# A change to a kernel

A Trainium2 kernel in raw Bass. Each change is traced through the code before it is run; then its result is given, and at the end why.

## The inputs

From the reference program:

~~~python
kernel_name = 'mk_sandwich_d2_jaxref_r8_a6b464'
~~~

The reference program's inputs, by name, type and shape:

~~~text
L0_attn_x: float32 [8, 256, 256]
L0_attn_Wq: float32 [256, 256]
L0_attn_Wk: float32 [256, 256]
L0_attn_Wv: float32 [256, 256]
L0_attn_Wo: float32 [256, 256]
L0_ffn_Wr: float32 [64, 256]
L0_ffn_router_bias: float32 [64]
L0_ffn_affinity: float32 [64, 4]
L0_ffn_te_W1: float32 [128, 256]
L0_ffn_te_b1: float32 [128]
L0_ffn_te_W2: float32 [4, 128]
L0_ffn_te_b2: float32 [4]
L0_ffn_Wg: float32 [64, 256, 64]
L0_ffn_Wu: float32 [64, 256, 64]
L0_ffn_Wd: float32 [64, 64, 256]
L0_ffn_Sg: float32 [2, 256, 256]
L0_ffn_Su: float32 [2, 256, 256]
L0_ffn_Sd: float32 [2, 256, 256]
L1_attn_Wq: float32 [128, 256]
L1_attn_Wk: float32 [128, 256]
L1_attn_Wv: float32 [256, 256]
L1_attn_Wog: float32 [256, 256]
L1_attn_Wig: float32 [8, 256]
L1_attn_big: float32 [8]
L1_attn_Wfg: float32 [8, 256]
L1_attn_bfg: float32 [8]
L1_attn_gamma: float32 [8, 32]
L1_attn_Wout: float32 [256, 256]
L1_ffn_w_gate: float32 [256, 1024]
L1_ffn_w_up: float32 [256, 1024]
L1_ffn_w_down: float32 [1024, 256]
~~~

## The kernel

This version passes the check below. Parts that the changes do not touch are left out, as marked.

~~~python
from contextlib import ExitStack
import numpy as np
import concourse.bass as bass
from concourse import mybir
ALU = mybir.AluOpType
ACT = mybir.ActivationFunctionType
AXX = mybir.AxisListType.X
F32 = mybir.dt.float32
F32R = mybir.dt.float32r
BF16 = mybir.dt.bfloat16
F16 = mybir.dt.float16
U32 = mybir.dt.uint32
P = 128
NB, T, D = 8, 256, 256
# ... lines 15 to 21 left out
E, FE, TOPK, ND = 64, 64, 4, 4
# ... lines 23 to 44 left out
def build(nc, io, out):
    ctx = ExitStack()
    with ctx:
# ... lines 48 to 51 left out
        SS = ctx.enter_context(nc.psum_tensor("S", [P, 2048], F32))
        S = [SS[:, i * 512:(i + 1) * 512] for i in range(4)]
        TT = ctx.enter_context(nc.psum_tensor("T", [P, 1024], F32))
# ... lines 55 to 65 left out
        rowid = sb("rowid", [P, NT, TOPK])
        iotah = sb("iotah", [P, P, TOPK], F16)
        topk16 = sb("topk16", [P, TOPK, NT], F16)
# ... lines 69 to 71 left out
        slots = sb("slots", [P, NT, TOPK], U32)
        wtop = sb("wtop", [P, NT, TOPK])
# ... lines 74 to 192 left out
        row = view([P, NT, TOPK])
        row_sum = view([P, NT, TOPK])
        row_hi = view([P, NT, TOPK], F16)
        row_lo = view([P, NT, TOPK], F16)
        at_lo, at_hi = ([view([P, 4, XB * TOPK], F16).rearrange("p i (x k) -> p i x k", k=TOPK) for _ in range(2)]
# ... lines 198 to 237 left out
        tiny = view([P, 1])
        gcol = view([P, 2, H1])
        dec = [view([P, 384]) for _ in range(2)] + [dec2]
        wt = [view([P, 384]) for _ in range(4)] + [lg_all[:].rearrange("p i e -> p (i e)")[:, i * 384:(i + 1) * 384]
                                                   for i in range(2)]
        sqT = view([P, KC, T])
        rT = view([P, KC, T])
        hT = view([P, KC, T])
        xn4 = view([P, 2, D])
        og = view([P, KC, T])
        late3 = view([P, TOPK, D])
        early3 = xn_all[:, 10:10 + TOPK, :]
        sum3 = xn_all[:, 10 + TOPK:12 + TOPK, :]
        def gathered(b, t, k):
            if b == 1:
                return gat1[:, t, k, :]
            return (early3, late3)[t][:, k, :] if b % 2 else gat[:, t, k, :]
        def sums(b):
            return sum1 if b == 1 else sum3 if b % 2 else sum0
        down_rows = (raw[:, :, 2 * KC * P:BW], lg_all[:].rearrange("p i e -> p (i e)").rearrange("p (n d) -> p n d", d=D))
        h1T = sb("h1T", [P, NB])
        tl = sb("tl", [NB, ND])
        tm = sb("tm", [NB, 1])
        td = sb("td", [NB, ND])
        names = """x_in x_more w_qk w_a w_te w_raw0 w_raw1 w_raw2 w_raw3 w_ffn w_c pool_c const_done
            ln_mv ln_rs
            a_xn a_xt a_xtc a_qk a_q a_k a_vps a_v a_sc a_mx a_nmx a_nmt a_nmh a_nm a_st a_exp a_cut a_pv a_zn a_ztc a_y
            a_wh a_wl a_xtl a_ztl a_yr a_xn2 a_x2t a_x2c a_xall a_xlo a_xm a_lg a_lgc
            t_mm t_vec t_act r_sub r_exp r_hot r_mask r_tot r_used r_ebc r_ebT r_eb r_w
            f_g f_u f_sg f_h f_hh f_hl f_wh f_wl f_blk f_rows
            x_st r_zero r_oh r_im r_inv sh_o0 sh_o1 e_xt e_xc e_gu e_sg e_h e_dn e_y e_w0 e_w1 e_w2 e_w3 e_x0 e_x1 e_x2 e_x3
            e_o0 e_o1 e_o2 e_o3 m_in m_in1 m_add
            c_xn c_xt c_xtc c_qk c_q c_k c_vog c_v c_eo c_gt c_tanh c_ef c_ls c_gates c_gT c_gcol c_em
            c_sd c_sc c_dec c_w c_pv c_sq c_hr c_ho c_y c_xn4 c_scan c_gmr c_emr c_ss c_d2 c_ad c_x4t c_xhi c_xall c_ones c_const
            d_g d_u d_sg d_h d_abs d_cmp d_hs d_dn d_half d_x w_down o_out
            turn_t c_oe c_ol c_den cha""".split()
        s = {n: sem(n) for n in names}
# ... lines 275 to 283 stand in the diff
        def hold(eng, name):
            eng.sem_inc(s[name], 1)
        def pair_weights(i):
            n = i % WRING
            return raw[:, n, :] if n < RING else more_weights[n - RING]
        def pair_loaded(i):
            n = i % WRING
            return (s[f"e_w{n}"], 0) if n < RING else (s[f"w_raw{n - RING}"], 16)
        def head_pairs(w):
            return w.rearrange("p c (n r e) -> p (c n) r e", r=2, e=HD0)
        def head_rows(w):
            return w.rearrange("p c (n e) -> p (c n) e", e=HD0)
        def twice(w):
            return head_rows(w).unsqueeze(2).to_broadcast([P, KC * H0, 2, HD0])
        def turned_banks(b, u):
            return 0 if b == NB - 1 and u % 2 else 2
        QK = (S[0], T1)
        def halves(bank):
            return bank[:].rearrange("p (a b) -> p a b", b=T)
        def bc(ap, shape):
            return ap.to_broadcast(shape)
        @block.sync
        def _(sp):
            rows = io["x"].rearrange("(n p) d -> p n d", p=P)
            sp.dma_start(x_sb[:, 0:2, :], rows[:, 0:2, :]).then_inc(s["x_in"], 16)
            for dst, name in ((wq0, "wq0"), (wk0, "wk0")):
                sp.dma_start(dst, io[name]).then_inc(s["w_qk"], 16)
            sp.wait_ge(s["x_in"], 16)
            sp.dma_start(x_sb[:, 2:NT, :], rows[:, 2:NT, :]).then_inc(s["x_more"], 16)
            for dst, name in ((wv0, "wv0"), (wo0, "wo0"), (wr, "wr")):
                sp.dma_start(dst, io[name]).then_inc(s["w_a"], 16)
            for dst, name in ((te1[:], "te1"), (te_b1[:], "te_b1"), (te2[:], "te2"), (aff[:], "aff")):
                sp.dma_start(dst, io[name]).then_inc(s["w_te"], 16)
            sp.dma_start(te_b2[:], io["te_b2"].partition_broadcast(NB)).then_inc(s["w_te"], 16)
            sp.dma_start(rbias[:], io["rbias"].partition_broadcast(P)).then_inc(s["w_te"], 16)
            for dst, name in ((wq1, "wq1"), (wk1, "wk1"), (wv1, "wv1"), (wog1, "wog1"), (wo1, "wo1"),
                              (wgates, "wgates"), (big, "big"), (bfg, "bfg")):
# ... lines 321 to 372 left out
        def _(pool):
            ch = Chain(pool, s["pool_c"])
            def ln_event(event, cp, n=2):
                pool.wait_ge(s["ln_mv"], event + 1)
                cp(pool.tensor_scalar(veps[:, 0:n], mv[:, 0:n, 1], LN_EPS, None, ALU.add))
                pool.tensor_tensor(rstd[:, 0:n], veps[:, 0:n], mhalf[:, 0:n], ALU.pow).then_inc(s["ln_rs"], 1)
# ... lines 379 to 394 left out
            cp = ch
# ... lines 396 to 406 left out
            ln_event(next(e), cp)
# ... lines 408 to 412 left out
            pool.iota(rowid[:], [[P, NT], [0, TOPK]], base=-NT * P, channel_multiplier=1, allow_small_or_imprecise_dtypes=True)
# ... lines 414 to 428 left out
            for i in range(-2, NB + 2):
# ... lines 430 to 432 left out
                for u in range(8):
                    if 0 <= i < NB:
                        causal(i, u)
                    if 0 <= i - 1 < NB and u in (3, 4):
                        ln_event(next(e), cp)
                if 0 <= i + 3 < NB:
                    ln_event(next(e), cp)
# ... lines 440 to 459 left out
            def gather_rows(b, places):
                if b == 2:
                    pool.wait_ge(s["m_add"], 1)
                elif b > 3:
                    pool.wait_ge(s["m_add"], 2 * b - 3)
                for n in places:
                    t, k = n // TOPK, n % TOPK
                    pool.indirect_dma_start(gathered(b, t, k), None, yd[:],
                                            bass.IndirectOffsetOnAxis(ap=slots[:, 2 * b + t, k:k + 1], axis=0)
                                            ).then_inc(s["m_in1" if b % 2 else "m_in"], 16)
            def shared_row(b):
                if b == 2:
                    pool.wait_ge(s["m_add"], 2)
                elif b > 3:
                    pool.wait_ge(s["m_add"], 2 * b - 2)
                if b % 2 == 0:
                    for k in range(2):
                        pool.wait_ge(s[f"sh_o{k}"], 16 * (b // 2 + 1))
                pool.dma_start(sums(b), shd[b * T:(b + 1) * T, :].rearrange("(t p) d -> p t d", p=P)
                               ).then_inc(s["m_in1" if b % 2 else "m_in"], 16)
            def gathers(b):
                if b == 0:
                    shared_row(b)
                gather_rows(b, range(2 * TOPK))
                if b:
                    shared_row(b)
            def bound_parts(b, cp):
                pool.wait_ge(s["c_scan"], b + 1)
                if b:
                    pool.wait_ge(s["c_emr"], b)
                cp(pool.tensor_copy(gM[0:H1, :], gm))
                pool.tensor_tensor(gM[32:32 + H1, :], gm, gM[0:H1, :], ALU.subtract).then_inc(s["c_gmr"], 1)
            pool.wait_ge(s["r_w"], 1)
            gathers(0)
            pool.wait_ge(s["e_y"], XPAIR)
            shared_row(1)
            gather_rows(1, (0, 1, 2, 3))
            pool.wait_ge(s["f_hl"], NPASS * NU * NJ)
            pool.memset(tiny, HEAD_EPS ** 1.5)
            pool.memset(ones32, 1.0).then_inc(s["c_ones"], 1)
            ln_event(ln_at["moe", 0], cp)
            gather_rows(1, (4, 5))
            ln_event(ln_at["in", 0], cp)
            gather_rows(1, (6, 7))
            gathers(2)
# ... lines 505 to 512 stand in the diff
                if b == 0:
# ... lines 514 to 519 stand in the diff
                if more:
                    gather_rows(b + 3, (2, 3))
                ln_event(ln_at["res", b - 1], cp)
                if more:
                    gather_rows(b + 3, (4,))
                if b + 2 < NB:
                    ln_event(ln_at["moe", b + 2], cp)
# ... lines 527 to 533 stand in the diff
            ln_event(ln_at["res", NB - 1], cp)
            for k in range(2 * NUNIT - 1):
                ln_event(base + k, cp, 4 if k == 2 * NUNIT - 4 else 2)
        @block.scalar
        def _(act):
            def input_copy(b):
                act.wait_ge(s["a_xt"], b + 1)
                act.activation(xn_p[:, 0], halves(O), ACT.Copy).then_inc(s["a_xtc"], 1)
            def query_copies(b, g):
                act.wait_ge(s["a_qk"], 4 * b + g + 1)
                act.activation(qh0, O[:, 0:T], ACT.Copy)
                act.activation(kh0[:, b % 2, g, :], O[:, T:2 * T], ACT.Copy).then_inc(s["a_q"], 1)
            def maxima_copy(b):
                act.wait_ge(s["a_nmt"], b + 1)
                act.activation(nmh, Z[:, 0:T], ACT.Copy).then_inc(s["a_nmh"], 1)
            def exponentials(b, u):
                n = 8 * b + u
                act.wait_ge(s["a_st"], n + 1)
                if n >= 6:
                    act.wait_ge(s["a_pv"], (n - 6) // 4 + 1)
                at = 512 * turned_banks(b, u)
                act.activation(pt[n % 6], SS[:, at:at + 1024].rearrange("p (r x) -> p r x", r=2)[:, :, 0:384], ACT.Exp
                               ).then_inc(s["a_exp"], 1)
            def output_copy(b, c):
                act.wait_ge(s["a_zn"], 2 * b + c + 1)
                act.activation(z_p[:, 0, c, :], zf, ACT.Copy).then_inc(s["a_ztc"], 1)
            def next_input_copies(b):
                act.wait_ge(s["a_x2t"], b + 1)
                if b:
                    act.wait_ge(s["a_xm"], b)
                act.activation(xn2T, halves(O), ACT.Copy).then_inc(s["a_x2c"], 1)
                act.activation(xr[:, 0, :, b * T:(b + 1) * T], halves(O), ACT.Copy).then_inc(s["a_xall"], 1)
            def attention(i):
                now, nxt, prev = 0 <= i < NB, 0 <= i + 1 < NB, 0 <= i - 1 < NB
                if now:
                    maxima_copy(i)
                if nxt:
                    query_copies(i + 1, 1)
# ... lines 572 to 681 left out
            def gate_functions(b):
                act.wait_ge(s["c_gt"], b + 1)
                act.activation(gi, T1[0:H1, 0:T], ACT.Tanh, bias=big15, scale=1.0 / CAP)
                act.activation(gf, T1[32:32 + H1, 0:T], ACT.Tanh, bias=bfg15, scale=1.0 / CAP).then_inc(s["c_tanh"], 1)
                act.preload_act_table_set("natural_log_exp_and_others")
                act.wait_ge(s["c_tanh"], b + 1)
                act.activation(gf, gf, ACT.Exp, scale=-CAP).then_inc(s["c_ef"], 1)
                act.wait_ge(s["c_ef"], b + 1)
                act.activation(gls, gf, ACT.Ln, bias=1.0).then_inc(s["c_ls"], 1)
            def query_copies1(b, g):
                act.wait_ge(s["c_qk"], b * 2 + g + 1)
                act.activation(q1[:, 0, g, :], QK[g][:, 0:T], ACT.Copy)
                act.activation(k1[:, 0, g, :], QK[g][:, T:2 * T], ACT.Copy, scale=0.25).then_inc(s["c_q"], 1)
            def value_copies1(b):
                act.wait_ge(s["c_vog"], b + 1)
                act.activation(v1.rearrange("p t h e -> p (t h e)"), S[2][:], ACT.Copy).then_inc(s["c_v"], 1)
                act.activation(og, halves(S[3]), ACT.Exp, scale=-1.0).then_inc(s["c_oe"], 1)
            def state_bounds(b, first=False):
                act.wait_ge(s["c_emr"], b + 1)
                if not first:
                    act.wait_ge(s["c_d2"], b)
                act.activation(emT, halves(T0 if first else S[1]), ACT.Exp).then_inc(s["c_em"], 1)
            def squares(b, first):
                act.wait_ge(s["c_pv"], b + 1)
                if not first:
                    act.wait_ge(s["c_ho"], b)
                act.activation(rT, halves(O), ACT.Abs).then_inc(s["c_sq"], 1)
                act.activation(sqT, halves(Z), ACT.Square).then_inc(s["c_sq"], 1)
            def squared_denominators(b):
                act.wait_ge(s["c_den"], b + 1)
                act.activation(rT, emT, ACT.Square, bias=tiny, scale=HEAD_EPS ** 0.5).then_inc(s["c_d2"], 1)
            def head_roots(b):
                act.wait_ge(s["c_ad"], b + 1)
                act.activation(rT, rT, ACT.Ln).then_inc(s["c_ol"], 1)
                act.wait_ge(s["c_ol"], b * 2 + 2)
                act.activation(rT, rT, ACT.Exp, scale=-0.5).then_inc(s["c_hr"], 1)
            def output_sigmoid(b):
                act.wait_ge(s["c_oe"], b + 1)
# ... lines 720 to 732 stand in the diff
                act.wait_ge(s["c_x4t"], b + 1)
                act.activation(xr[:, 0, :, bass.ds(b * T, T)], halves(T0), ACT.Copy).then_inc(s["c_xhi"], 1)
            def last_high_weights(n):
                act.wait_ge(s["w_ffn"], 16 * (n // RING + 1))
                act.activation(lastw[:, n, 0, 0:2 * KC * P], raw[:, n % RING, 0:2 * KC * P], ACT.Copy
                               ).then_inc(s["f_wh"], 1)
            def mlstm(b, first, last):
                for h in range(H1):
                    if (first or last) and h % 2 == 0:
                        last_high_weights(h // 2 + (RING if last else 0))
                    act.wait_ge(s["c_sd"], b * H1 + h + 1)
                    if h >= 3:
                        act.wait_ge(s["c_w"], b * H1 + h - 2)
                    act.activation(dec[h % 3][:, 0:256], S[2 + h % 2][:, 0:256], ACT.Exp, bias=gcol[:, 0, h:h + 1])
# ... lines 747 to 769 stand in the diff
            act.wait_ge(s["c_const"], 1)
            gate_functions(0)
            for k in range(2):
                act.wait_ge(s[f"sh_o{k}"], 16 * NQ)
            projections_out(0, True)
            mlstm(0, True, False)
            with act.Fori(1, NB - 1) as b:
                mlstm(b, False, False)
            mlstm(NB - 1, False, True)
            def silu(i):
                act.wait_ge(s["d_g"], i + 1)
                if i >= 2:
                    act.wait_ge(s["d_h"], i - 1)
                act.activation(sgl[i % 2], S[i % 2][:], ACT.Silu).then_inc(s["d_sg"], 1)
            def magnitudes(i):
                act.wait_ge(s["d_h"], i + 1)
                if i >= 4:
                    act.wait_ge(s["d_cmp"], (i - 4) // 2 + 1)
                act.activation(ab[:, i % 4, :], hb[:, i % 8, :], ACT.Abs).then_inc(s["d_abs"], 1)
            silu(0)
            for i in range(STEPS):
                magnitudes(i)
                if i + 1 < STEPS:
                    silu(i + 1)
                if i == 9:
                    final_input_copy(NB - 1)
        @block.tensor
        def _(pe):
            def transposes(src, bank):
                for t in range(2):
                    for c in range(KC):
                        last = pe.transpose(bank[:, c * T + t * P:c * T + (t + 1) * P], src[:, t, c * P:(c + 1) * P],
                                            ident[:])
                return last
            def project(dst, lhs, rhs, t):
                for c in range(KC):
                    last = pe.matmul(dst, lhs[:, c, t * P:(t + 1) * P], rhs[:, c, :], start=(c == 0), stop=(c == KC - 1))
# ... lines 807 to 1022 left out
            def block_rows(c):
# ... lines 1024 to 1027 left out
                for j in range(4 * TOPK):
                    i, k = divmod(j, TOPK)
                    last = pe.matmul(S[3][:, 0:XB], at_lo[c % 2][:, i, :, k], at_hi[c % 2][:, i, :, k],
                                     start=(c == 0 and j == 0), stop=(c == 3 and j == 4 * TOPK - 1))
# ... lines 1032 to 1132 left out
                        r0, o = 64 * half, b * EW + 2 * P
                        last = pe.matmul(Y[i % 2][:, half * 512 + b * P:half * 512 + (b + 1) * P],
                                         hx[r0:r0 + 64, i % 2, b * P:(b + 1) * P],
                                         pair_weights(i)[r0:r0 + 64, o:o + P],
                                         start=True, stop=True)
                last.then_inc(s["e_dn"], 1)
            pe.wait_ge(s["f_rows"], 2 * (NQ - 1))
            pe.wait_ge(s["f_sg"], AHEAD)
            pe.wait_ge(s["f_h"], AHEAD)
            pe.wait_ge(s["r_inv"], 1)
            pe.wait_ge(s["r_eb"], 1)
            expert_transposes(0)
            for i in range(XPAIR):
                if i + 1 < XPAIR:
                    expert_transposes(i + 1)
                expert_gate_up(i)
                if i:
                    expert_down(i - 1)
            expert_down(XPAIR - 1)
            pe.wait_ge(s["e_h"], XPAIR)
            pe.wait_ge(s["e_y"], XPAIR)
            for n in range(AHEAD, NQ * NJ):
                gate(n)
                up(n)
                if n >= AHEAD + 2:
                    down_unit(n - 2)
            down_unit(NQ * NJ - 2)
            down_unit(NQ * NJ - 1)
            pe.wait_ge(s["f_rows"], 2 * NQ)
            pe.wait_ge(s["w_c"], 144)
            pe.wait_ge(s["c_const"], 1)
            def input_transposes1(b):
                pe.wait_ge(s["c_xn"], b + 1)
                transposes(xn, T1).then_inc(s["c_xt"], 1)
            def gates(b):
                pe.wait_ge(s["c_xtc"], b + 1)
                for c in range(KC):
# ... lines 1170 to 1176 stand in the diff
                    for c in range(KC):
                        last = pe.matmul(S[3][:, g * T:(g + 1) * T], wog1[:, c, g * P:(g + 1) * P], xnT[:, c, :],
                                         start=(c == 0), stop=(c == KC - 1))
# ... lines 1180 to 1185 stand in the diff
                gate_columns(b, S[1] if first else T1)
                if not first:
                    bound_rows(b, S[1])
                decays(b, 0)
                if not first:
                    pe.wait_ge(s["c_gcol"], b + 1)
                    queries_keys(b, 1)
            def bound_rows(b, bank):
                pe.wait_ge(s["c_gmr"], b + 1)
                hold(pe, "turn_t")
                for g in range(2):
                    last = pe.matmul(bank[:, g * T:(g + 1) * T], sel4[:, g, :], gM, start=True, stop=True)
                last.then_inc(s["c_emr"], 1)
            def head_sums(b):
                pe.wait_ge(s["c_sq"], b * 2 + 2)
                hold(pe, "turn_t")
                pe.matmul(O, same_head[:], sqT.rearrange("p g t -> p (g t)"), start=True, stop=True
                          ).then_inc(s["c_ss"], 1)
            def queries_keys(b, g):
                if g:
                    pe.wait_ge(s["c_tanh"], b + 1)
                for w, o in ((wq1, 0), (wk1, T)):
                    for c in range(KC):
                        last = pe.matmul(QK[g][:, o:o + T], w[:, c, g * P:(g + 1) * P], xnT[:, c, :],
                                         start=(c == 0), stop=(c == KC - 1))
                last.then_inc(s["c_qk"], 1)
            def gate_columns(b, bank):
                pe.wait_ge(s["c_gates"], b + 1)
                hold(pe, "turn_t")
                for t in range(2):
                    last = pe.transpose(bank[:, t * H1:(t + 1) * H1], gG[:, t * P:(t + 1) * P], ident[0:H1, 0:H1])
                last.then_inc(s["c_gT"], 1)
            def decays(b, pair):
                if pair:
                    pe.wait_ge(s["c_dec"], b * H1 + 2 * pair)
                else:
                    pe.wait_ge(s["c_v"], b + 1)
                    pe.wait_ge(s["c_oe"], b + 1)
                for h in (2 * pair, 2 * pair + 1):
# ... lines 1225 to 1230 left out
            def scores1(b, pair, first):
                heads = (2 * pair, 2 * pair + 1)
                if pair:
                    pe.wait_ge(s["c_w"], b * H1 + 2 * pair)
# ... lines 1235 to 1238 left out
                if pair % 2 == 0:
                    pe.wait_ge(s["c_k"], b * 2 + pair // 2 + 1)
# ... lines 1241 to 1252 left out
                    pe.wait_ge(s["c_ho"], b)
                hold(pe, "turn_t")
                for what in range(2):
                    for half in range(2):
                        for j in range(4):
                            h = 4 * g + j
                            side = ones32 if what else v1[:, half, h, :]
                            last = pe.matmul((Z, O)[what][32 * j:32 * j + 32, g * T + half * P:(g + 1) * T], side,
                                             wt[h % 6][:, 256 * half:(384 if half else 256)],
                                             start=(g == 0 and half == 0), stop=True, skip_group_check=True)
                return last
            def final_input_transposes(b):
                pe.wait_ge(s["c_xn4"], b + 1)
                transposes(xn4, T0).then_inc(s["c_x4t"], 1)
            def hidden(i):
                u, n = divmod(i, NI)
                if i >= 2:
                    pe.wait_ge(s["d_sg"], i - 1)
                tok = slice(u * 512, (u + 1) * 512)
                gate_up(S[i % 2], 0, lastw[:, n], tok).then_inc(s["d_g"], 1)
                if i >= 2:
                    pe.wait_ge(s["d_h"], i - 1)
                gate_up(S[2 + i % 2], 1, lastw[:, n], tok).then_inc(s["d_u"], 1)
            def mlstm(b, first, last):
                for p in range(H1 // 2):
                    if p:
                        decays(b, p)
                    scores1(b, p, first)
                    if p == 1 and not first:
                        output_rows(b)
                    if p == 2:
                        values1(b, 0, first)
                    if p == (3 if first else 2) and not last:
                        input_transposes1(b + 1)
                    if p == 3 and first:
                        bound_rows(b, T0)
                    if p == 3 and not last:
# ... lines 1290 to 1300 stand in the diff
                    hidden(0)
                    hidden(1)
            def output_rows(n):
                pe.wait_ge(s["c_ho"], n)
                pe.wait_ge(s["c_xall"], n)
                for t in range(2):
                    last = project(T0[:, t * D:(t + 1) * D], hT, wo1, t)
                last.then_inc(s["c_y"], 1)
            input_transposes1(0)
            gates(0)
            projections(0, True)
            mlstm(0, True, False)
            with pe.Fori(1, NB - 1) as b:
                mlstm(b, False, False)
            mlstm(NB - 1, False, True)
            def down2(i):
                u, n = divmod(i, NI)
                pe.wait_ge(s["d_hs"], i + 1)
                if i == 0:
                    pe.wait_ge(s["w_down"], 32)
                    pe.wait_ge(s["c_ho"], NB)
                if i == NI:
                    pe.wait_ge(s["c_xall"], NB + 1)
                if n == 0 and u >= 2:
                    pe.wait_ge(s["d_x"], u - 1)
                for t in range(4):
                    last = down_tile(i, t)
                last.then_inc(s["d_dn"], 1)
            def down_tile(i, t):
                u, n = divmod(i, NI)
                bank, o = ROWS[2 * ((u + 1) % 2) + t // 2], (t % 2) * D
                last = pe.matmul(bank[:, o:o + D], hb[:, i % 8, t * P:(t + 1) * P], down_rows[n // RING][:, n % RING, :],
                                 start=n == 0 and t % 2 == 0, stop=n == NI - 1, skip_group_check=True)
                if n == NI - 1 and t == 1:
                    last.then_inc(s["d_half"], 1)
                return last
            def down_last():
# ... lines 1338 to 1345 left out
            for i in range(STEPS + 6):
# ... lines 1347 to 1350 left out
                if i == 9:
                    final_input_transposes(NB - 1)
# ... lines 1353 to 1356 left out
        def _(dve):
# ... lines 1358 to 1404 left out
            def maxima(b, u):
                h = 2 * (u ^ 1)
                pair = (SS[:, 0:1024], TT[:])[u % 2].rearrange("p (r x) -> p r x", r=2)
                dve.wait_ge(s["a_sc"], 8 * b + u + 1)
                dve.tensor_reduce(nmx[:, 0, h:h + 2], pair[:, :, 0:P], AXX, ALU.max, negate=True)
                dve.tensor_reduce(nmx[:, 1, h:h + 2], pair[:, :, P:3 * P], AXX, ALU.max, negate=True
# ... lines 1411 to 1562 left out
            def add_marks(k):
                if k == TOPK - 1:
# ... lines 1565 to 1606 left out
            def token_slots():
                dve.tensor_scalar(slots[:], top[:, :, 0:TOPK], -1.0, None, ALU.add)
                dve.tensor_scalar(row, top[:, :, 0:TOPK], -1.0, None, ALU.add)
                chr_(dve.tensor_scalar(row_sum, top[:, :, 0:TOPK], 1.0 / P, 63.5 / P, ALU.mult, ALU.add))
# ... lines 1611 to 1613 left out
            def mark_rows(c):
                if c >= 2:
                    dve.wait_ge(s["r_im"], c - 1)
                for at, row_part in ((at_hi, row_hi), (at_lo, row_lo)):
                    last = dve.tensor_tensor(at[c % 2], bc(iotah[:].unsqueeze(1), [P, 4, XB, TOPK]),
                                             bc(row_part[:, 4 * c:4 * c + 4, :].unsqueeze(2), [P, 4, XB, TOPK]),
# ... lines 1620 to 1638 left out
            def router_step(n):
# ... lines 1640 to 1647 left out
                if n == 4:
                    best_experts(range(NT // 2, NT))
                    chr_(dve.tensor_copy(topk16[:], topi[:, :, 0:TOPK].rearrange("p i k -> p k i")))
# ... lines 1651 to 1708 left out
            def moe_sum(b, ch, places=range(TOPK)):
                dve.wait_ge(s["m_in1" if b % 2 else "m_in"], 16 * 9 * (b // 2 + 1))
                for k in places:
                    for t in range(2):
                        last = dve.scalar_tensor_tensor(sums(b)[:, t, :], gathered(b, t, k), wtop[:, 2 * b + t, k:k + 1],
                                                        sums(b)[:, t, :], ALU.mult, ALU.add)
                    ch(last)
                if TOPK - 1 in places:
                    dve.sem_inc(s["m_add"], 1)
            def moe_stats(b, ch):
                ln_moments([sums(b)[:, t, :] for t in range(2)], ch)
            def moe_add(b, ch, tmp=tmp):
                dve.wait_ge(s["ln_rs"], ln_at["moe", b] + 1)
                ch(ln_apply([tmp[:, t, :] for t in range(2)], [sums(b)[:, t, :] for t in range(2)]))
                rows = x_sb[:, 2 * b:2 * b + 2, :]
                ch(dve.tensor_tensor(rows, rows, tmp, ALU.add))
                dve.sem_inc(s["m_add"], 1)
            base = 3 * NB
            def input_stats1(b, ch):
                ln_moments([tile(2 * b + t) for t in range(2)], ch)
# ... lines 1729 to 1731 left out
            dve.tensor_copy(iotah[:], bc(iota[:].unsqueeze(2), [P, P, TOPK]))
# ... lines 1733 to 1762 left out
            moe_sum(0, ch)
            moe_stats(0, ch)
            moe_add(0, ch, tmp0)
            input_stats1(0, ch)
            def input_norm1(b):
                dve.wait_ge(s["ln_rs"], ln_at["in", b] + 1)
                ln_apply([xn[:, t, :] for t in range(2)], [tile(2 * b + t) for t in range(2)]).then_inc(s["c_xn"], 1)
            def scans(b, ch):
                dve.wait_ge(s["c_ls"], b + 1)
                if b:
                    dve.wait_ge(s["c_gmr"], b)
# ... lines 1774 to 1786 left out
            def key_value_copies(b, g):
                dve.wait_ge(s["c_q"], b * 2 + g + 1)
                dve.scalar_tensor_tensor(q1[:, 1, g, :], q1[:, 0, g, :], negm[:, 0:1], QK[g][:, 0:T], ALU.mult, ALU.add)
                dve.scalar_tensor_tensor(k1[:, 1, g, :], QK[g][:, T:2 * T], 0.25, k1[:, 0, g, :], ALU.mult, ALU.subtract
                                         ).then_inc(s["c_k"], 1)
            def output_stats1(b, ch):
                dve.wait_ge(s["c_y"], b + 1)
                ln_moments([T0[:, t * D:(t + 1) * D] for t in range(2)], ch)
            def output_norm1(b, ch):
                dve.wait_ge(s["ln_rs"], ln_at["out", b] + 1)
                ch(ln_apply([tmp[:, t, :] for t in range(2)], [T0[:, t * D:(t + 1) * D] for t in range(2)]))
            def residual1(b, ch):
                res = x_sb[:, bass.ds(2 * b, 2), :]
                ch(dve.tensor_tensor(res, res, tmp, ALU.add))
                ln_moments([tile(2 * b + t) for t in range(2)], ch)
            def final_input_norm(b):
                dve.wait_ge(s["ln_rs"], ln_at["res", b] + 1)
                ln_apply([xn4[:, t, :] for t in range(2)], [tile(2 * b + t) for t in range(2)]).then_inc(s["c_xn4"], 1)
            def final_input_low(b):
                dve.wait_ge(s["c_xhi"], b + 1)
                dve.tensor_tensor(xr[:, 1, :, bass.ds(b * T, T)], halves(T0), xr[:, 0, :, bass.ds(b * T, T)],
                                  ALU.subtract).then_inc(s["c_xall"], 1)
            def weights1(b, h):
                dve.wait_ge(s["c_dec"], b * H1 + h + 1)
                dve.wait_ge(s["c_sc"], b * H1 + h + 1)
                dve.tensor_tensor(wt[h % 6], dec[h % 3], S[h % 2][:, 0:384], ALU.mult).then_inc(s["c_w"], 1)
            def last_low_weights(n):
                dve.wait_ge(s["f_wh"], NSH + n + 1)
                dve.tensor_tensor(lastw[:, n, 1, 0:2 * KC * P], raw[:, n % RING, 0:2 * KC * P],
                                  lastw[:, n, 0, 0:2 * KC * P], ALU.subtract).then_inc(s["f_wl"], 1)
            def largest_denominators(b):
                dve.wait_ge(s["c_sq"], 2 * b + 1)
                dve.wait_ge(s["c_em"], b + 1)
                dve.tensor_tensor(emT, rT, emT, ALU.max).then_inc(s["c_den"], 1)
            def head_variances(b):
                dve.wait_ge(s["c_ss"], b + 1)
                dve.wait_ge(s["c_d2"], b + 1)
                dve.tensor_tensor(rT, halves(O), rT, ALU.add).then_inc(s["c_ad"], 1)
            def head_product(b, ch):
                dve.wait_ge(s["c_hr"], b + 1)
                dve.wait_ge(s["c_eo"], b + 1)
                ch(dve.tensor_tensor(sqT, halves(Z), rT, ALU.mult))
                dve.tensor_tensor(hT, sqT, eo, ALU.mult).then_inc(s["c_ho"], 1)
            def mlstm(b, ch, first, last):
                def pair(p):
                    weights1(b, 2 * p)
                    weights1(b, 2 * p + 1)
                    if first or last:
                        last_low_weights(p + (RING if last else 0))
# ... lines 1836 to 1888 stand in the diff
            moe_sum(1, ch)
            scans(0, ch)
            gate_rows(0, ch)
            gate_columns(0)
            key_value_copies(0, 0)
            key_value_copies(0, 1)
            for b in range(NB):
                mlstm(b, ch, b == 0, b == NB - 1)
            base += 4 * NB
            def product(i):
                dve.wait_ge(s["d_sg"], i + 1)
                dve.wait_ge(s["d_u"], i + 1)
                if i >= 8:
                    dve.wait_ge(s["d_dn"], i - 7)
                dve.tensor_tensor(hb[:, i % 8, :], sgl[i % 2], S[2 + i % 2][:], ALU.mult).then_inc(s["d_h"], 1)
            def order_pair(q, p):
                dve.wait_ge(s["d_abs"], 4 * q + 2 * p + 2)
                one, two = ab[:, 2 * p, :], ab[:, 2 * p + 1, :]
                for k, op in ((3 * p, ALU.max), (1 + p, ALU.min)):
                    dve.tensor_tensor(ordered[:, k, :], one, two, op)
                dve.tensor_tensor(first_wins[:, p, :], one, two, ALU.is_ge).then_inc(s["d_cmp"], 1)
            def compare_pairs(q):
                dve.wait_ge(s["d_cmp"], 2 * q + 2)
                ch(dve.tensor_tensor(plus, ordered[:, 0:2, :], ordered[:, 2:4, :], ALU.is_ge))
                ch(dve.tensor_tensor(across, plus[:, 0, :], plus[:, 1, :], ALU.add))
            def tallies():
                both = bc(across.unsqueeze(1), [P, 2, 512])
                dve.tensor_tensor(minus, both, first_wins, ALU.subtract)
                ch(dve.tensor_tensor(plus, both, first_wins, ALU.add))
            rules = ((plus[:, 0, :], ALU.is_ge, 2.0), (minus[:, 0, :], ALU.is_ge, 1.0),
                     (minus[:, 1, :], ALU.is_le, 0.0), (plus[:, 1, :], ALU.is_le, 1.0))
            def sparsify(i):
                tally, keep, least = rules[i % 4]
                dve.scalar_tensor_tensor(hb[:, i % 8, :], tally, least, hb[:, i % 8, :],
                                         keep, ALU.mult).then_inc(s["d_hs"], 1)
            ROWS = (T0, T1, Z, O)
            def unit_halves(u):
# ... lines 1926 to 1944 left out
            def last_rows(i):
                if i == 0:
                    head_product(NB - 1, ch)
                if i == 5:
                    output_stats1(NB - 1, ch)
                if i == 6:
                    output_norm1(NB - 1, ch)
                    residual1(NB - 1, ch)
                if i == 8:
                    final_input_norm(NB - 1)
                if i == 10:
                    final_input_low(NB - 1)
# ... lines 1957 to 2040 left out
~~~

## The check

Each version is built for the chip and then run in the instruction-level simulator with its race detector on. The run must end, and the outputs must be finite and agree with the reference within bounds. A version can fail by a data race, a semaphore race, a deadlock, NaN or inf, wrong values, a read of memory that it has not written, or a refusal by the build. The simulator fills memory that was never written with NaN and refuses most reads of bytes that still belong to an earlier tile.

## Change 1, to the kernel above

~~~diff
--- before.py
+++ after.py
@@ -275,9 +275,9 @@
         xnd = nc.dram_tensor("xnd", (NT * P, D), F32, kind="Internal").ap()
         yd = nc.dram_tensor("yd", (XB * P, D), F32, kind="Internal").ap()
         shd = nc.dram_tensor("shd", (NT * P, D), F32, kind="Internal").ap()
-        ln_order = [("moe", 0), ("in", 0), ("moe", 1), ("in", 1), ("moe", 2)]
+        ln_order = [("moe", 0), ("in", 0), ("moe", 1), ("in", 1), ("moe", 2), ("in", 2)]
         for b in range(1, NB):
-            ln_order += [("in", b + 1)] * (b + 1 < NB) + [("out", b - 1), ("res", b - 1)] + [("moe", b + 2)] * (b + 2 < NB)
+            ln_order += [("out", b - 1), ("res", b - 1)] + [("moe", b + 2), ("in", b + 2)] * (b + 2 < NB)
         ln_order += [("out", NB - 1), ("res", NB - 1)]
         ln_at = {what: 3 * NB + i for i, what in enumerate(ln_order)}
         block = ctx.enter_context(nc.Block())
@@ -505,8 +505,7 @@
             for b in range(NB):
                 if b == 0:
                     ln_event(ln_at["moe", 1], cp)
-                if b + 1 < NB:
-                    ln_event(ln_at["in", b + 1], cp)
+                    ln_event(ln_at["in", 1], cp)
                 more = b + 3 < NB
                 if b and more:
                     gather_rows(b + 3, (0, 1))
@@ -514,6 +513,8 @@
                     ln_event(ln_at["moe", 2], cp)
                     bound_parts(0, cp)
                     bound_parts(1, cp)
+                    pool.wait_ge(s["c_gmr"], 2)
+                    ln_event(ln_at["in", 2], cp)
                     gathers(3)
                     continue
                 ln_event(ln_at["out", b - 1], cp)
@@ -527,7 +528,12 @@
                 if b + 1 < NB:
                     bound_parts(b + 1, cp)
                 if more:
-                    gather_rows(b + 3, (5, 6, 7))
+                    gather_rows(b + 3, (5,))
+                if b + 2 < NB:
+                    pool.wait_ge(s["c_gmr"], b + 2)
+                    ln_event(ln_at["in", b + 2], cp)
+                if more:
+                    gather_rows(b + 3, (6, 7))
                     shared_row(b + 3)
             base += 4 * NB
             ln_event(ln_at["out", NB - 1], cp)
@@ -720,13 +726,14 @@
                 act.activation(og, og, ACT.Ln, bias=1.0).then_inc(s["c_ol"], 1)
                 act.wait_ge(s["c_ol"], b * 2 + 1)
                 act.activation(eo, og, ACT.Exp, scale=-1.0).then_inc(s["c_eo"], 1)
-            def projections_out(b, first=False):
+            def projections_out(b, first=False, before=False):
                 value_copies1(b)
+                if before:
+                    final_input_copy(b - 2)
                 query_copies1(b, 0)
                 if first:
                     query_copies1(b, 1)
                 else:
-                    head_roots(b - 1)
                     state_bounds(b)
                 act.wait_ge(s["c_gcol"], b + 1)
             def final_input_copy(b):
@@ -747,23 +754,24 @@
                     act.activation(dec[h % 3][:, 256:384], S[2 + h % 2][:, 256:384], ACT.Exp,
                                    bias=gcol[:, 1, h:h + 1]).then_inc(s["c_dec"], 1)
                     if h == 1 and not first:
+                        head_roots(b - 1)
+                    if h == 3 and not first:
                         query_copies1(b, 1)
                     if h == (7 if first else 5) and not last:
                         input_copy1(b + 1)
-                        act.preload_act_table_set("exp_and_others")
                 if first:
                     state_bounds(b, True)
                 if not last:
+                    act.preload_act_table_set("exp_and_others")
                     gate_functions(b + 1)
                 squares(b, first)
                 output_sigmoid(b)
                 squared_denominators(b)
-                if not first:
-                    final_input_copy(b - 1)
                 if not last:
                     act.wait_ge(s["c_eo"], b + 1)
-                    projections_out(b + 1)
+                    projections_out(b + 1, before=not first)
                 else:
+                    final_input_copy(b - 1)
                     head_roots(b)
             act.preload_act_table_set("exp_and_others")
             input_copy1(0)
@@ -1170,7 +1178,7 @@
                     last = pe.matmul(T1[0:32 + H1, 0:T], wgates[:, c, :], xnT[:, c, :], start=(c == 0),
                                      stop=(c == KC - 1))
                 last.then_inc(s["c_gt"], 1)
-            def projections(b, first=False):
+            def projections(b, first=False, before=False):
                 for t in range(2):
                     project(S[2][:, t * D:(t + 1) * D], xnT, wv1, t)
                 for g in range(2):
@@ -1180,6 +1188,8 @@
                 last.then_inc(s["c_vog"], 1)
                 if not first:
                     head_sums(b - 1)
+                if before:
+                    final_input_transposes(b - 2)
                 queries_keys(b, 0)
                 if first:
                     queries_keys(b, 1)
@@ -1290,11 +1300,10 @@
                         gates(b + 1)
                 last_mm = values1(b, 1, first)
                 last_mm.then_inc(s["c_pv"], 1)
-                if not first:
+                if not last:
+                    projections(b + 1, before=not first)
+                else:
                     final_input_transposes(b - 1)
-                if not last:
-                    projections(b + 1)
-                else:
                     head_sums(b)
                     pe.wait_ge(s["f_wl"], NSH + NI)
                     pe.wait_ge(s["c_xall"], 3)
@@ -1836,53 +1845,47 @@
                 if not first:
                     head_variances(b - 1)
                 pair(0)
-                if not first:
-                    head_product(b - 1, ch)
-                    key_value_copies(b, 1)
                 if first:
                     moe_stats(1, ch)
-                else:
-                    if b + 1 < NB:
-                        moe_add(b + 1, ch)
-                    if not last:
-                        input_stats1(b + 1, ch)
-                pair(1)
-                if first:
+                    pair(1)
                     moe_add(1, ch)
                     input_stats1(1, ch)
+                    pair(2)
+                    input_norm1(1)
+                    pair(3)
+                    moe_sum(2, ch)
                 else:
+                    head_product(b - 1, ch)
+                    pair(1)
+                    key_value_copies(b, 1)
                     if not last:
                         input_norm1(b + 1)
+                    pair(2)
+                    output_stats1(b - 1, ch)
                     if b + 2 < NB:
                         moe_sum(b + 2, ch, range(0, 2))
-                    output_stats1(b - 1, ch)
-                pair(2)
-                if first:
-                    input_norm1(1)
-                else:
+                    output_norm1(b - 1, ch)
+                    pair(3)
+                    residual1(b - 1, ch)
                     if b + 2 < NB:
-                        moe_sum(b + 2, ch, range(2, 3))
-                    output_norm1(b - 1, ch)
-                    residual1(b - 1, ch)
-                pair(3)
-                if not first:
-                    if b + 2 < NB:
-                        moe_sum(b + 2, ch, range(3, TOPK))
+                        moe_sum(b + 2, ch, range(2, TOPK))
                     final_input_norm(b - 1)
                 if b + 2 < NB:
-                    if first:
-                        moe_sum(b + 2, ch)
                     moe_stats(b + 2, ch)
                 if not last:
                     scans(b + 1, ch)
                     gate_rows(b + 1, ch)
                 largest_denominators(b)
+                if b + 2 < NB:
+                    moe_add(b + 2, ch)
+                    input_stats1(b + 2, ch)
+                if not first and not last:
+                    final_input_low(b - 1)
                 if not last:
                     gate_columns(b + 1)
                     key_value_copies(b + 1, 0)
                 else:
                     head_variances(b)
-                if not first:
                     final_input_low(b - 1)
             input_norm1(0)
             dve.wait_ge(s["c_ones"], 1)
~~~

### Trace

**1. The hunks.**
- `ln_order`: `("in", b+2)` now follows `("moe", b+2)`; this alters the `ln_mv`/`ln_rs` numbers only.
- Pool: `in` events move after `bound_parts`, behind a new `c_gmr` wait; gathers (5),(6,7) are split around them.
- ACT: `projections_out` gains `before` and runs `final_input_copy(b - 2)` (T0 to `xr`). `head_roots(b - 1)` moves to h == 1, `query_copies1(b, 1)` to h == 3, and the exp preload to after the head loop.
- PE: `final_input_transposes` (T0) moves into `projections`, after `head_sums`.
- DVE: `mlstm` is reordered; `moe_add`/`input_stats1` of b+2 move to the tail, and `final_input_low` moves before `gate_columns`.

**2. Do the three event orders agree?**
The list reads moe0, in0, moe1, in1, moe2, in2, then out0, res0, moe3, in3 and so on; b = 5 gives out4, res4, moe7, in7; b = 6 gives out5, res5; b = 7 gives out6, res6; then out7, res7. The count is 6 + 14 + 10 + 2 = 32, matching `base += 4 * NB`.

Pool: moe0 and in0 come before the loop; b = 0 issues moe1, in1, moe2, in2; b = 1 issues out0, res0, moe3, in3; b = 7 issues out6, res6.

DVE: `mlstm(0)` issues moe_stats(1), input_stats1(1), moe_stats(2), input_stats1(2). `mlstm(1)` issues output_stats1(0), residual1(0), moe_stats(3), input_stats1(3). The three sequences are equal.

**3. Is `rstd` or `mv` overwritten before use?**
Each statistic must be applied before the next moments. in2 is computed at the end of `mlstm(0)`, and `input_norm1(2)` in `mlstm(1)` precedes `output_stats1(0)`. out0 is applied by `output_norm1(0)` before `residual1(0)`; res0 by `final_input_norm(0)` before `moe_stats(3)`; moe3 by `moe_add(3)` before `input_stats1(3)`. `scans` and `gate_rows` lie between moe and its use, with no new moments visible there. One event is outstanding at a time.

**4. Can Pool wait on DVE in a circle?**
At b = 0, `bound_parts(0)` needs moe2 first. DVE reaches `moe_stats(2)` after `pair(3)`, which needs `scores1(0,3)`; PE issues that before `bound_rows(0, T0)` waits on `c_gmr`. `input_transposes1(1)` needs `input_norm1(1)`, which stands before `pair(3)` on DVE.

`scans(1)` waits `c_gmr` 1, supplied by `bound_parts(0)`. `bound_parts(1)` waits `c_scan` 2 and `c_emr` 1; then `c_gmr` 2 is its own increment. `input_stats1(2)` needs moe2's `ln_rs`, already issued by Pool.

Middle trip b = 3: Pool issues out2, res2, moe5, `bound_parts(4)`, in5; DVE issues those stats, then `scans(4)`, and only then `moe_add(5)` and in5. No cycle.

**5. Do gathers still find free buffers?**
`m_add` after `moe_sum(k)` is 2k+1 and after `moe_add(k)` 2k+2, since every `moe_add(k)` still precedes `moe_sum(k+1)`. At Pool b = 1, `gather_rows(4, …)` waits 5, that is `moe_sum(2)`, from `mlstm(0)`. `shared_row(4)` waits 6, that is `moe_add(2)`, in the tail of `mlstm(0)`. At b = 4, row 7 waits 11 and 12, from block 5, finished in `mlstm(3)`.

The split `moe_sum` increments only when `TOPK - 1 in places`, so rows 0–1 do not release the buffer. The gathers for b+2 are all issued in Pool iteration b-1, whose last event in(b+1) comes from `mlstm(b-1)`, so `moe_sum(b+2)` can proceed.

**6. T0: can transposes or rows overwrite a live value?**
`projections(b + 1, before=not first)` transposes block b-1, as before. `c_xn4` ≥ b follows `final_input_norm(b-1)`, which on DVE follows `output_norm1(b-1)`, the last T0 reader. ACT copies T0 after `c_x4t`, and DVE reads T0 after `c_xhi`, so those reads do not collide in the bank.

The next writer, `output_rows(b+1)`, waits `c_xall` b+1. The constants `NB + 1` and 3 imply one increment outside the final rows, in a part left out; with it, b+1 means `final_input_low(b-1)` has finished. It is issued in the tail of `mlstm(b)`, earlier than that wait.

**7. Does the new place of `final_input_low` close a cycle?**
For b = 1, DVE waits `c_xhi` 1 before `gate_columns(2)`. ACT reaches `final_input_copy(0)` after `value_copies1(2)`, which needs `c_vog` 3, and after `squared_denominators(1)`, which needs `c_den` 2 already given by `largest_denominators(1)`. PE does vog, `head_sums(1)` (`c_sq` 4, ACT earlier) and the transposes before anything that needs `c_gcol`. It closes forward.

At b = 7 PE issues transposes(6), then `head_sums(7)`; DVE takes `head_variances(7)` then low(6); ACT copies 6 then roots(7). Neither wait depends on the later one.

**8. `rT` and `emT` after `head_roots` moved.**
`state_bounds(b)` now precedes roots(b-1); it writes `emT` after `c_d2` b, when `squared_denominators(b-1)` has read it. The roots use only `rT`, after `c_ad` b from `head_variances(b-1)`, which opens DVE's `mlstm(b)`. ACT has then issued both exponentials of pair 0, so `pair(0)` can complete and `head_product(b-1)` gets `c_hr`. `squares(b)` waits `c_ho` b before rewriting `rT`.

`c_ol` counts sigmoid(0) = 1, roots(0) = 2, sigmoid(1) = 3, up to roots(7) = 16, fitting `b * 2 + 1` and `b * 2 + 2`.

**9. T1 with the later query copies.**
`queries_keys(b,1)` fills T1; ACT copies at h == 3; `key_value_copies(b,1)` follows `pair(1)`. `input_transposes1(b+1)` overwrites T1 at p == 2 but waits `c_xn` b+2, from `input_norm1(b+1)`, placed after the key copies on DVE.

Can this stall? `pair(1)` needs heads 2 and 3, whose scores use group 0; ACT issues exp 3 before the copy. `scores1(b,2)` waits `c_k` 2b+2, which DVE gives after `pair(1)`. `output_rows(b)` on PE before that needs `c_ho` b, given after `pair(0)`. ACT's `input_copy1(b+1)` at h == 5 needs `c_xt`, reached by PE without heads 6 or 7. No stall.

**10. Tables and remaining data.**
The natural-log set holds both exp and ln, as the Trainium skill's ScalarE page says. It is active from `gate_functions` through the next head loop, which now includes Ln in `head_roots`; the exp set is preloaded just before Tanh. The loop enters and leaves with the natural-log set.

`tmp` lives from `output_norm1` across `pair(3)` to `residual1`; weights touch only `wt`, `dec` and S. `wt[0]` for head 6 is rewritten after `c_sc`, which PE issues after `values1(b,0)`. `xn4` is rewritten only after the preceding `c_xhi` wait. In the Fori trips, b+1-2 runs from 0 to 5, so `xr` offsets stay in bounds.

**11. Weighing.**
No wait lacks its producer and no moved access loses its order. The riskiest is the later T0 transpose and copy against the next `output_rows`; `pe.wait_ge(s["c_xall"], n)` closes it. The left-out `Chain` and wait lines leave a small residue. The forecast is that this version passes.

Verdict before the run: it passes the check (chance of passing: 86 in 100).

### Result

The version passed the check. It also gave the right result on a Trainium2 chip.

## Why change 1 passed

A near version failed with a data race:

~~~text
RaceCondition: Serialization hazard (Pool instruction with Q7 core 0 writing SBUF partitions 32-47 then Pool instruction with Q7 core 2 writing SBUF partitions 32-47): the earlier instruction is Pool instruction #392 and engine Pool is only synchronized with Pool instructions through #391 when the current instruction issues; two Q7 cores both reading, or both writing, the same 16 SBUF partitions at the same time can corrupt data and hang the Pool engine (seen on trn2 hardware). Make the Pool engine wait for the earlier instruction's completion before it issues the current one.
Earlier instruction:
[cut]
~~~

From that version to this one:

~~~diff
--- before.py
+++ after.py
@@ -514,4 +514,5 @@
                     bound_parts(0, cp)
                     bound_parts(1, cp)
+                    pool.wait_ge(s["c_gmr"], 2)
                     ln_event(ln_at["in", 2], cp)
                     gathers(3)
@@ -530,4 +531,5 @@
                     gather_rows(b + 3, (5,))
                 if b + 2 < NB:
+                    pool.wait_ge(s["c_gmr"], b + 2)
                     ln_event(ln_at["in", b + 2], cp)
                 if more:
~~~

The weak place is the moved `ln_event(ln_at["in", b + 2], cp)` behind `bound_parts`: directly at b = 0, with at most a gather between them in later trips. `bound_parts` ends with `pool.tensor_tensor(gM[32:32 + H1, :], ...)`, whose operand starts at partition 32, so Q7 core 0 writes partitions 32-47. The event's first instruction writes `veps[:, 0:n]` from partition 0, so core 2 writes the same partitions. The tensors differ; the cores' partitions clash.

The event's own `ln_mv` wait does not order them: DVE now makes the "in" statistics in the tail of `mlstm`, without waiting for that newest `gM` write. `pool.wait_ge(s["c_gmr"], 2)` and `pool.wait_ge(s["c_gmr"], b + 2)` wait for that write's own increment.

The near version lacks just these two lines, and its message gives core 0, then core 2, on partitions 32-47. The pair is likely `bound_parts(1)` and in2. The deciding rule is the message's; the Trainium skill's GPSIMD page adds that consecutive Pool instructions are no barrier between cores.

Before the change, in2's statistics followed `pair(0)` of block 1, hence PE's `pe.wait_ge(s["c_gmr"], b + 1)` in `bound_rows`, which ordered them.

The trace in hindsight. The forecast was right. Steps 2 to 9 carry it by finding producers and orders, but the sharpest risk was missed: step 4 reads the new wait only as "`c_gmr` 2 is its own increment", true, without asking what it protects. No step compares the start partitions of neighbouring Pool instructions, and step 11 ranks T0 as riskiest. Recounted: 6 + 14 + 10 + 2 = 32 events; `m_add` 5, 6, 11, 12; `c_ol` ends at 16. Step 6 rests on an inferred left-out increment of `c_xall`, step 10 partly on left-out `c_sc` lines. The pass settles the doubt about left-out `Chain` and wait lines for this build in the simulator; the chip run also gave the right result.

To carry over. When a Pool compute instruction is moved next to another whose operands start at a different partition, map each one's Q7 cores from its own start partition and look for a wait on the earlier one's completion, even if the tensors differ.
